# A change to a kernel

A Trainium2 kernel in raw Bass. Each change is traced through the code before it is run; then its result is given, and at the end why.

## The inputs

From the reference program:

~~~python
kernel_name = 'mk_cond_seq_d2_seqx_r2_dd6e07'
~~~

The reference program's inputs, by name, type and shape:

~~~text
x: float32 [8, 1024, 512]
cond_2048: float32 [8, 1024]
mask_BxS_ff1: float32 [8, 1024]
L0_cond_norm_w: float32 [512]
L0_cond_norm_b: float32 [512]
L0_cond_q_w: float32 [512, 512]
L0_cond_q_b: float32 [512]
L0_cond_k_w: float32 [512, 512]
L0_cond_k_b: float32 [512]
L0_cond_v_w: float32 [512, 512]
L0_cond_v_b: float32 [512]
L0_cond_emb_w: float32 [1024, 1024]
L0_cond_emb_b: float32 [1024]
L0_cond_sb_norm_w: float32 [512]
L0_cond_sb_norm_b: float32 [512]
L0_cond_out_w: float32 [512, 512]
L0_cond_out_b: float32 [512]
L1_cond_ln_g: float32 [512]
L1_cond_ln_b: float32 [512]
L1_cond_ada_w: float32 [1536, 1024]
L1_cond_ada_b: float32 [1536]
L1_cond_in_proj_w: float32 [2048, 512]
L1_cond_conv_w: float32 [1024, 4]
L1_cond_conv_b: float32 [1024]
L1_cond_x_proj_w: float32 [96, 1024]
L1_cond_dt_proj_w: float32 [1024, 64]
L1_cond_dt_proj_b: float32 [1024]
L1_cond_A_log: float32 [1024, 16]
L1_cond_D_param: float32 [1024]
L1_cond_out_proj_w: float32 [512, 1024]
~~~

## The kernel

This version passes the check below. Parts that the changes do not touch are left out, as marked.

~~~python
import numpy as np
from contextlib import ExitStack
import concourse.bass as bass
from concourse import mybir
from concourse.alu_op_type import AluOpType as ALU
F32 = mybir.dt.float32
F32R = mybir.dt.float32r
ACT = mybir.ActivationFunctionType
P = 128
B, T, D = 8, 1024, 512
H, HD = 16, 32
TE = 1024
DI, NS, DTR, DC = 1024, 16, 64, 4
XD = DTR + 2 * NS
NT = T // P
KD = D // P
KE = TE // P
ND = DI // P
HG = P // HD
G = D // P
TB = T // 512
DG = 2
DL = ND // DG
EPS = 1e-5
BIG = 1e6
TILES = HG * NT
HALF = NT // 2
SR = 4
M_LAG, T_LAG, A_LAG = 1, 3, 4
C_LAG = A_LAG + HALF - 1
Y_LAG = C_LAG + 1
PRO = 10
COLS = {}
# ... lines 34 to 38 left out
NPAR = _at
class Signal:
    def __init__(self, sem, per, first=0):
        self.sem, self.per, self.first = sem, per, first
    def reach(self, eng, b, n, alone=False):
        eng.wait_ge(self.sem, b * self.per + (n + self.first))
        if alone:
            eng.nop(nofuse=True)
def build(nc, x, condT, mask, params, q_w, k_w, v_w, v_b, emb_w, emb_b, out_w, out_b,
          adaT, ada_b, inT, xpT, dtT, D_row, opT, out):
    ctx = ExitStack()
    with ctx:
        def sb(name, shape):
            return ctx.enter_context(nc.sbuf_tensor(name, shape, F32))
        def sig(name, per, first=0):
            return Signal(ctx.enter_context(nc.semaphore(name)), per, first)
        b_rows = nc.dram_tensor("b_rows", (NS, T), F32).ap()
        gate_rows = nc.dram_tensor("gate_rows", (B, D), F32).ap()
        x1_keep = nc.dram_tensor("x1_keep", (P, NT * D), F32).ap()
        area_xT = sb("area_xT", [P, KD, T])
        area_w1 = sb("area_w1", [P, KD * T])
        area_w2 = sb("area_w2", [P, KD * T])
        area_u = sb("area_u", [P, ND * T])
        area_dt = sb("area_dt", [P, DL * T])
        area_h = sb("area_h", [P, 2 * DL * T])
        area_s = sb("area_s", [P, 4 * T])
        area_acc = sb("area_acc", [P, NT * DI])
        xdT = sb("xdT", [P, T])
        xT = area_xT
        X = area_u[:, 0:NT * D].rearrange("p (n d) -> p n d", n=NT)
        Y = area_u[:, NT * D:2 * NT * D].rearrange("p (n d) -> p n d", n=NT)
# ... lines 70 to 72 left out
        V = area_acc[:, 4 * T:5 * T].rearrange("p (m c) -> p m c", m=NT)
        mask_add = area_acc[:, 5 * T:6 * T]
        yT = area_acc[:, 6 * T:6 * T + 2 * P].rearrange("p (r c) -> p r c", r=2)
        q_stack = ctx.enter_context(nc.sbuf_tensor("q_stack", [P, 2, T], F32R))
        k_stack = ctx.enter_context(nc.sbuf_tensor("k_stack", [P, 2, T], F32R))
        PT = area_h[:, :].rearrange("p (r m c) -> p r m c", r=2, m=NT)
        S = area_s[:, 0:SR * T].rearrange("p (r t) -> p r t", r=SR)
# ... lines 80 to 84 left out
        wz = area_w1[:, :].rearrange("p (k c) -> p k c", k=KD)
        wp = area_w2[:, :].rearrange("p (k c) -> p k c", k=ND)
        U = area_u[:, :].rearrange("p (n t) -> p n t", n=ND)
        dT = area_dt[:, :].rearrange("p (n t) -> p n t", n=DL)
        hs = area_h[:, :].rearrange("p (r n t) -> p r n t", r=2, n=DL)
# ... lines 90 to 92 left out
        XW = T + 8
        xin = area_h[:, 0:2 * XW].rearrange("p (r t) -> p r t", r=2)
        cv = area_h[:, 2 * XW:2 * XW + 2 * T].rearrange("p (r t) -> p r t", r=2)
        dtmp = area_h[:, 0:DL * T].rearrange("p (r t) -> p r t", r=DL)
        wxp = area_h[:, 5 * T:5 * T + ND * XD].rearrange("p (k c) -> p k c", k=ND)
        D_bc = area_h[:, 6 * T:7 * T]
        sz = area_h[:, 0:2 * DI].rearrange("p (r d) -> p r d", r=2)
        ygT = area_h[:, 2 * DI:4 * DI].rearrange("p (r k c) -> p r k c", r=2, k=ND)
        res = area_h[:, 4 * DI:4 * DI + 2 * D].rearrange("p (r d) -> p r d", r=2)
        x1t = area_h[:, 4 * DI + 2 * D:4 * DI + 4 * D].rearrange("p (r d) -> p r d", r=2)
        par = sb("par", [P, NPAR])
        def col(name, i, n=1):
            at = COLS[name][0]
            return par[:, at + i:at + i + n]
        ident = sb("ident", [P, P])
        vb_bc = area_w2[:, 0:D]
        ob_bc = area_w2[:, D:2 * D]
        gate_bc = sb("gate_bc", [P, D])
        wdt = sb("wdt", [P, DI])
        C_nat = sb("C_nat", [P, NT, NS])
        negA = sb("negA", [P, ND * NS])
        gain0, shift0 = sb("gain0", [P, B * KD]), sb("shift0", [P, B * KD])
        gain1, shift1 = sb("gain1", [P, B * KD]), sb("shift1", [P, B * KD])
        stats = sb("stats", [P, NT, 6])
        mv = sb("mv", [P, NT, 2])
        rv = sb("rv", [P, NT])
        rstd = sb("rstd", [P, NT])
        nmr = sb("nmr", [P, NT])
        negmax = sb("negmax", [P, TILES])
        den = sb("den", [P, TILES])
        rden = sb("rden", [P, TILES])
        warm = sb("warm", [P, 1])
        emb_st = area_h[:, :].rearrange("p (k c) -> p k c", k=KE)
        ada_st = [area_acc[:, k * 3 * D:(k + 1) * 3 * D] if k < 5 else area_u[:, (k - 5) * 3 * D:(k - 4) * 3 * D]
                  for k in range(KE)]
        silu_c = area_dt[:, 0:KE * B].rearrange("p (k b) -> p k b", k=KE)
        condc = area_dt[:, KE * B:2 * KE * B].rearrange("p (k b) -> p k b", k=KE)
        erow = area_xT[0:B, :, :].rearrange("p k t -> p (k t)")[:, 0:5 * D]
        ebias = area_s[0:B, 0:5 * D]
# ... lines 132 to 134 left out
        ps = ctx.enter_context(nc.psum_tensor("ps", [P, 8, 512], F32))
        def banks(i, n=TB):
            return ps[:, i:i + n, :].rearrange("p a c -> p (a c)")
        s_par = sig("params_loaded", 0)
# ... lines 139 to 147 left out
        s_gate = sig("gate_stored", 0)
# ... lines 149 to 155 left out
        s_wz = sig("wz_loaded", 16)
        s_wp = sig("wp_loaded", 16)
        s_gbc = sig("gate_broadcast", 16)
        s_x1s = sig("x1_stored", 16)
        s_x1l = [sig(f"x1_tile_loaded{r}", 16 * NT // 2) for r in range(2)]
# ... lines 161 to 163 left out
        class Norm:
            def __init__(self, n):
                self.stats = sig(f"{n}_stats", NT)
                self.mv = sig(f"{n}_mean_var", NT)
                self.small = sig(f"{n}_small_steps", 3)
                self.rstd = sig(f"{n}_rstd", 1)
                self.xhat = sig(f"{n}_xhat", NT)
                self.tp = sig(f"{n}_transposed", 2 * KD)
                self.ready = sig(f"{n}_ready", 2 * KD)
# ... lines 173 to 208 left out
        s_dl = sig("dt_log", ND)
        s_dt = sig("dt_ready", ND)
        s_du = sig("dtu_ready", ND)
        UN = ND * NS
        s_dbu = sig("dbu_ready", UN, DL + 1)
        s_da = sig("da_ready", UN)
        s_h = sig("h_ready", UN, 2)
        s_ht = sig("h_transposed", DG * NS * NT, NT + 1)
        s_acc = sig("acc_added", DG * NS * NT, NT + 1)
        s_zp = sig("z_projected", NT, 1)
        s_sz = sig("silu_z_ready", NT)
        s_yg = sig("gated", NT, 1)
        s_ygt = sig("gated_transposed", NT)
        s_yge = sig("gatedT_ready", NT)
        s_o = sig("ssm_out_projected", NT, 1)
        s_og = sig("out_gated", NT, 1)
        s_oa = sig("out_ready", NT)
        block = ctx.enter_context(nc.Block())
        @block.sync
        def _(sp):
            for r in range(2):
                sp.sem_inc(s_out[r].sem, s_out[r].first)
                sp.sem_inc(s_stk[r].sem, s_stk[r].first)
            sp.dma_start(par[:, :], params).then_inc(s_par.sem, 16)
            sp.dma_start(condc, condT.rearrange("(k p) b -> p k b", p=P)).then_inc(s_par.sem, 16)
            sp.dma_start(ebias[:, 0:2 * D], emb_b.partition_broadcast(B)).then_inc(s_par.sem, 16)
            sp.dma_start(ebias[:, 2 * D:5 * D], ada_b.partition_broadcast(B)).then_inc(s_par.sem, 16)
            sp.dma_start(wdt[0:DTR, :], dtT).then_inc(s_par.sem, 16)
            for k in range(KE):
                sp.dma_start(emb_st[:, k, :], emb_w[k * P:(k + 1) * P, :]).then_inc(s_emb.sem, 16)
                sp.dma_start(ada_st[k], adaT[k * P:(k + 1) * P, :]).then_inc(s_emb.sem, 16)
            sp.wait_ge(s_erb.sem, 1)
            sp.dma_start(gate_rows, erow[:, 4 * D:5 * D]).then_inc(s_gate.sem, 16)
            sp.wait_ge(s_gate.sem, 16)
            sp.wait_ge(s_pro.sem, PRO)
            with sp.Fori(0, B) as b:
                s_o.reach(sp, b, 0, alone=True)
                with sp.Fori(0, G) as g:
                    s_qk.reach(sp, b, g * 2)
                    sp.dma_start(wq, q_w[:, bass.ds(g * P, P)].rearrange("(k p) c -> p k c", p=P)).then_inc(s_wqk.sem, 16)
                    sp.dma_start(wk, k_w[:, bass.ds(g * P, P)].rearrange("(k p) c -> p k c", p=P)).then_inc(s_wqk.sem, 16)
                    for j in range(HG):
                        s_sc.reach(sp, b, g * TILES + (j - 1) * NT)
# ... lines 252 to 260 left out
                s_vev.reach(sp, b, 2 * G)
                sp.dma_start(wx, inT[:, 0:DI].rearrange("(k p) c -> p k c", p=P)).then_inc(s_wx.sem, 16)
                s_av.reach(sp, b, G * HG * 2)
                sp.dma_start(wxp, xpT.rearrange("(k p) c -> p k c", p=P)).then_inc(s_xpd.sem, 16)
                sp.dma_start(D_bc, D_row.partition_broadcast(P)).then_inc(s_xpd.sem, 16)
                s_x1.reach(sp, b, NT)
                sp.dma_start(x1_keep, area_u[:, 0:NT * D]).then_inc(s_x1s.sem, 16)
                sp.dma_start(wz, inT[:, DI:2 * DI].rearrange("(k p) c -> p k c", p=P)).then_inc(s_wz.sem, 16)
                s_ip.reach(sp, b, ND)
                sp.dma_start(wp, opT.rearrange("(k p) c -> p k c", p=P)).then_inc(s_wp.sem, 16)
                s_xde.reach(sp, b, 1)
                sp.dma_start(b_rows, xdT[DTR:DTR + NS, :]).then_inc(s_bst.sem, 16)
                s_bst.reach(sp, b, 16, alone=True)
                for dg in range(DG):
                    with sp.Fori(0, NS // 2) as i:
                        for q in range(2):
                            s_dbu.reach(sp, b, i * (2 * DL) + DL * (dg * NS + q - 1))
                            sp.dma_start(bb[:, q, :], b_rows[bass.ds(i * 2 + q, 1), :].rearrange("a t -> (a t)")
                                         .partition_broadcast(P)).then_inc(s_bb[q].sem, 16)
                s_acc.reach(sp, b, DG * NS * NT)
                s_x1s.reach(sp, b, 16)
                for n in range(2):
                    sp.dma_start(x1t[:, n, :], x1_keep[:, n * D:(n + 1) * D]).then_inc(s_x1l[n].sem, 16)
                for n in range(NT):
                    s_oa.reach(sp, b, n + 1)
                    sp.dma_start(out[bass.ds(b, 1), n * P:(n + 1) * P, :].rearrange("a p d -> (a p) d"),
                                 res[:, n % 2, :]).then_inc(s_out[n % 2].sem, 16)
                    if n + 2 < NT:
                        sp.dma_start(x1t[:, n % 2, :], x1_keep[:, (n + 2) * D:(n + 3) * D]).then_inc(s_x1l[n % 2].sem, 16)
            for r in range(2):
                sp.wait_ge(s_out[r].sem, s_out[r].first + B * NT // 2 * 16)
        @block.gpsimd
        def _(pool):
            pool.sem_inc(s_dbu.sem, s_dbu.first)
            pool.memset(ident[:, :], 0.0).then_inc(s_ones.sem, 1)
            pool.wait_ge(s_ones.sem, 1)
            pool.memset(wdt[DTR:P, :], 0.0).then_inc(s_ones.sem, 1)
            pool.wait_ge(s_ones.sem, 2)
            pool.memset(xdT[XD:P, :], 0.0).then_inc(s_ones.sem, 1)
            pool.wait_ge(s_ones.sem, 3)
            pool.affine_select(out=ident[:, :], in_=ident[:, :], compare_op=ALU.not_equal, fill=1.0, base=0,
                               pattern=[[-1, P]], channel_multiplier=1).then_inc(s_ones.sem, 1)
            pool.wait_ge(s_pro.sem, PRO)
            pool.wait_ge(s_gate.sem, 16)
            with pool.Fori(0, B) as b:
                s_dbu.reach(pool, b, 0, alone=True)
                pool.dma_start(X, x[bass.ds(b, 1), :, :].rearrange("a (n p) d -> p (a n) d", p=P)).then_inc(s_x.sem, 16)
                s_yg.reach(pool, b, 0, alone=True)
                pool.dma_start(mask_add, mask[bass.ds(b, 1), :].rearrange("a t -> (a t)").partition_broadcast(P)
                             ).then_inc(s_mask.sem, 16)
                s_zp.reach(pool, b, 0, alone=True)
                pool.dma_start(wv, v_w.rearrange("(k p) c -> p k c", p=P)).then_inc(s_wvo.sem, 16)
                pool.dma_start(wo, out_w.rearrange("(k p) c -> p k c", p=P)).then_inc(s_wvo.sem, 16)
                s_o.reach(pool, b, 0, alone=True)
                pool.dma_start(vb_bc, v_b.partition_broadcast(P)).then_inc(s_wvo.sem, 16)
                pool.dma_start(ob_bc, out_b.partition_broadcast(P)).then_inc(s_wvo.sem, 16)
                s_og.reach(pool, b, 0, alone=True)
                pool.dma_start(gate_bc[:, :], gate_rows[bass.ds(b, 1), :].rearrange("a t -> (a t)").partition_broadcast(P)
                             ).then_inc(s_gbc.sem, 16)
                s_wvo.reach(pool, b, 64)
                for n in range(NT):
                    n0.xhat.reach(pool, b, NT)
                    pool.tensor_tensor(X[:, n, :], X[:, n, :], ob_bc[:, :], ALU.add).then_inc(s_xob.sem, 1)
                for dg in range(DG):
                    for dl in range(DL):
                        n = dg * DL + dl
                        s_dt.reach(pool, b, n + 1)
                        if n == 0:
                            s_ut.reach(pool, b, NT)
                        pool.tensor_tensor(U[:, n, :], U[:, n, :], dT[:, dl, :], ALU.mult).then_inc(s_du.sem, 1)
                    with pool.Fori(0, NS // 2) as i:
                        for q in range(2):
                            for dl in range(DL):
                                k = (dg * NS + q) * DL + dl
                                if q == 0:
                                    s_du.reach(pool, b, dg * DL + dl + 1)
                                if dl == 0:
                                    s_bb[q].reach(pool, b, i * 16 + 16 * (dg * NS // 2 + 1))
                                s_h.reach(pool, b, i * (2 * DL) + k - 1)
                                pool.tensor_tensor(dbu[:, dl % 2, :], U[:, dg * DL + dl, :], bb[:, q, :], ALU.mult
                                                   ).then_inc(s_dbu.sem, 1)
        @block.scalar
        def _(act):
            act.wait_ge(s_par.sem, 16 * 5)
            nc.scalar.activation(silu_c, condc, ACT.Silu).then_inc(s_silc.sem, 1)
            nc.scalar.activation(negA[:, :], col("alog", 0, ND * NS), ACT.Exp).then_inc(s_ea.sem, 1)
            def norm_act(N, b, gains, shifts, func):
                N.small.reach(act, b, 2)
                nc.scalar.activation(rstd[:, :], rv[:, :], ACT.Sqrt).then_inc(N.rstd.sem, 1)
                for hf in range(2):
                    for k in range(KD):
                        N.tp.reach(act, b, hf * KD + k + 1, alone=True)
                        nc.scalar.activation(xT[:, k, hf * 512:(hf + 1) * 512], ps[:, hf * KD + k, :], func,
                                             scale=gains(k), bias=shifts(k)).then_inc(N.ready.sem, 1)
            act.wait_ge(s_pro.sem, PRO)
            with act.Fori(0, B) as b:
                norm_act(n0, b, lambda k: col("nw", k), lambda k: col("nb", k), ACT.Identity)
                nc.scalar.activation(warm[:, :], negA[:, 0:1], ACT.Exp).then_inc(s_warm.sem, 1)
                with act.Fori(0, G) as g:
                    for i, (part, name) in enumerate(((q_part, "qb"), (k_part, "kb"))):
                        s_qk.reach(act, b, g * 2 + i + 1, alone=True)
                        if i == 0:
                            for r in range(2):
                                s_stk[r].reach(act, b, g * 256, alone=True)
                        nc.scalar.activation(part[0].bitcast(F32R), banks(2 * i), ACT.Identity,
                                             bias=par[:, bass.ds(g + COLS[name][0], 1)]).then_inc(s_hi.sem, 1)
                    for s in range(M_LAG, TILES + T_LAG):
                        t = s - M_LAG
# ... lines 369 to 373 left out
                        if t >= 0:
# ... lines 375 to 383 left out
                            nc.scalar.activation(PT[:, (t // HALF) % 2, HALF:NT, c * P:(c + 1) * P],
                                                 ps[:, 5, :].rearrange("p (m c) -> p m c", m=HALF),
                                                 ACT.Copy).then_inc(s_pa.sem, 1)
                norm_act(n1, b, lambda k: gain0[:, bass.ds(b * KD + k, 1)], lambda k: shift0[:, bass.ds(b * KD + k, 1)],
                         ACT.Silu)
# ... lines 389 to 391 left out
                for n in range(ND + 1):
                    if n < ND:
# ... lines 394 to 400 left out
                        nc.scalar.activation(cv[:, n % 2, :], banks(2 * (n % 4)), ACT.Identity,
                                             scale=col("cw", n * DC + DC - 1), bias=col("cb", n)).then_inc(s_c0.sem, 1)
                    m = n - 1
                    if m >= 0:
                        if m == 0:
                            s_x1s.reach(act, b, 16)
                        s_cv.reach(act, b, (DC - 1) * (m + 1))
                        nc.scalar.activation(U[:, m, :], cv[:, m % 2, :], ACT.Silu).then_inc(s_u.sem, 1)
                s_xd.reach(act, b, 1)
                nc.scalar.activation(xdT[0:XD, :], banks(0)[0:XD, :], ACT.Copy).then_inc(s_xde.sem, 1)
                for dg in range(DG):
                    for dl in range(DL):
                        s_dm.reach(act, b, dg * DL + dl + 1)
                        nc.scalar.activation(dtmp[:, dl, :], dtmp[:, dl, :], ACT.Exp).then_inc(s_de.sem, 1)
                    for dl in range(DL):
                        s_de.reach(act, b, dg * DL + dl + 1)
                        nc.scalar.activation(dtmp[:, dl, :], dtmp[:, dl, :], ACT.Ln, bias=1.0).then_inc(s_dl.sem, 1)
                    nc.scalar.activation(warm[:, :], negA[:, 0:1], ACT.Exp).then_inc(s_warm.sem, 1)
                    s_dt.reach(act, b, (dg + 1) * DL, alone=True)
                    with act.Fori(0, NS // 2) as i:
                        for q in range(2):
                            for dl in range(DL):
                                k = (dg * NS + q) * DL + dl
                                s_h.reach(act, b, i * (2 * DL) + k - 1, alone=True)
                                nc.scalar.activation(banks(2 * (dl % 2)), dT[:, dl, :], ACT.Exp,
                                                     scale=negA[:, bass.ds(i * 2 + ((dg * DL + dl) * NS + q), 1)]
                                                     ).then_inc(s_da.sem, 1)
                for s in range(NT + 1):
                    if s < NT:
                        s_zp.reach(act, b, s + 1)
                        if s >= 2:
                            s_yg.reach(act, b, s - 1)
                        elif s == 0:
                            s_acc.reach(act, b, DG * NS * NT)
                        nc.scalar.activation(sz[:, s % 2, :], banks(2 * (s % 2)), ACT.Silu).then_inc(s_sz.sem, 1)
                    t = s - 1
                    if t >= 0:
                        s_ygt.reach(act, b, t + 1)
                        if t >= 2:
                            s_o.reach(act, b, t - 1)
                        nc.scalar.activation(ygT[:, t % 2, :, :].rearrange("p k c -> p (k c)"), banks(4), ACT.Copy
                                             ).then_inc(s_yge.sem, 1)
        @block.vector
        def _(dve):
            v = nc.vector
            dve.sem_inc(s_h.sem, s_h.first)
            dve.sem_inc(s_acc.sem, s_acc.first)
            dve.sem_inc(s_yg.sem, s_yg.first)
            dve.sem_inc(s_og.sem, s_og.first)
            dve.wait_ge(s_er.sem, 1)
# ... lines 451 to 455 left out
            for scale_i, shift_i, w, bb_, gain, shift in ((0, 1, "sw", "sb", gain0, shift0), (3, 2, "lg", "lb", gain1, shift1)):
                def by_b(a):
                    return a[:, :].rearrange("p (b k) -> p k b", k=KD)
                def chan(name):
                    return col(name, 0, KD).unsqueeze(2).to_broadcast([P, KD, B])
                v.tensor_scalar_add(one_plus, ecol[:, scale_i], 1.0).then_inc(s_pro.sem, 1)
                dve.wait_ge(s_pro.sem, at + 1)
                v.tensor_tensor(by_b(gain), one_plus, chan(w), ALU.mult).then_inc(s_pro.sem, 1)
                v.tensor_tensor(prod, one_plus, chan(bb_), ALU.mult).then_inc(s_pro.sem, 1)
                dve.wait_ge(s_pro.sem, at + 3)
                v.tensor_tensor(by_b(shift), prod, ecol[:, shift_i], ALU.add).then_inc(s_pro.sem, 1)
                dve.wait_ge(s_pro.sem, at + 4)
                at += 4
            dve.wait_ge(s_ea.sem, 1)
            v.tensor_scalar_mul(negA[:, :], negA[:, :], -1.0).then_inc(s_pro.sem, 1)
            assert at + 1 == PRO
            dve.wait_ge(s_pro.sem, PRO)
            def norm_dve(N, b, src, arrived):
                for n in range(NT):
                    arrived(n)
# ... lines 476 to 484 left out
                v.scalar_tensor_tensor(out=nmr[:, :], in0=mv[:, :, 0], scalar=-1.0, in1=rstd[:, :],
                                       op0=ALU.mult, op1=ALU.mult).then_inc(N.small.sem, 1)
                N.small.reach(dve, b, 3)
                for n in range(NT):
                    v.tensor_scalar(xhat[:, n, :], src[:, n, :], rstd[:, n:n + 1], nmr[:, n:n + 1],
                                    ALU.mult, ALU.add).then_inc(N.xhat.sem, 1)
            with dve.Fori(0, B) as b:
                norm_dve(n0, b, X, lambda n: s_x.reach(dve, b, 16) if n == 0 else None)
                s_mask.reach(dve, b, 16)
                v.tensor_scalar(mask_add, mask_add, -1.0, BIG, ALU.add, ALU.mult).then_inc(s_madd.sem, 1)
                s_madd.reach(dve, b, 1)
                s_wvo.reach(dve, b, 64, alone=True)
                with dve.Fori(0, G) as g:
# ... lines 498 to 507 left out
                    v.tensor_tensor(V, V, par[:, bass.ds(b * NT + COLS["mask"][0], NT)].unsqueeze(2)
                                    .to_broadcast([P, NT, P]), ALU.mult).then_inc(s_vev.sem, 1)
                    for s in range(M_LAG, TILES + Y_LAG):
                        t = s - M_LAG
# ... lines 512 to 562 left out
                for n in range(ND):
                    s_c0.reach(dve, b, n + 1)
                    for i in range(DC - 1):
                        if i:
                            s_cv.reach(dve, b, (DC - 1) * n + i)
                        v.scalar_tensor_tensor(out=cv[:, n % 2, :], in0=xin[:, n % 2, i:i + T],
                                               scalar=col("cw", n * DC + i), in1=cv[:, n % 2, :],
                                               op0=ALU.mult, op1=ALU.add).then_inc(s_cv.sem, 1)
                s_ct.reach(dve, b, 1)
                v.tensor_copy(C_nat[:, :, :], banks(2).rearrange("p (n c) -> p n c", n=NT)[:, :, DTR + NS:XD]
                              ).then_inc(s_cn.sem, 1)
                s_xpd.reach(dve, b, 32)
                for n in range(NT):
                    s_ut.reach(dve, b, n + 1)
                    v.tensor_tensor(acc[:, n, :], banks(4 + 2 * (n % 2)), D_bc[:, :], ALU.mult).then_inc(s_ai.sem, 1)
                s_ai.reach(dve, b, NT)
                s_cn.reach(dve, b, 1)
                for dg in range(DG):
# ... lines 581 to 587 left out
                    for dl in range(DL):
                        n = dg * DL + dl
                        s_dl.reach(dve, b, n + 1)
                        v.scalar_tensor_tensor(out=dT[:, dl, :], in0=banks(2 * dl), scalar=col("dtb", n),
                                               in1=dtmp[:, dl, :], op0=ALU.add, op1=ALU.max).then_inc(s_dt.sem, 1)
                    s_dt.reach(dve, b, (dg + 1) * DL, alone=True)
                    def scan(r, q, dl):
                        k = (dg * NS + r) * DL + dl
                        s_da.reach(dve, b, k + 1)
                        s_dbu.reach(dve, b, k + 1)
                        if dl == 0:
                            s_ht.reach(dve, b, NT * (dg * NS + r - 1))
                        v.tensor_tensor_scan(out=hs[:, q, dl, :], data0=banks(2 * (dl % 2)), data1=dbu[:, dl % 2, :],
                                             initial=0.0, op0=ALU.mult, op1=ALU.add).then_inc(s_h.sem, 1)
                    def add(r, n):
                        k = (dg * NS + r) * NT + n
                        s_ht.reach(dve, b, k + 1)
                        s_acc.reach(dve, b, k + 1 - NT)
                        part = acc[:, n, dg * 512:(dg + 1) * 512]
                        c_col = C_nat[:, n, r:r + 1] if isinstance(r, int) else C_nat[:, n, bass.ds(r, 1)]
                        v.scalar_tensor_tensor(out=part, in0=ps[:, 4 + n % 4, :], scalar=c_col, in1=part,
                                               op0=ALU.mult, op1=ALU.add).then_inc(s_acc.sem, 1)
                    def scan_and_add(r, q):
                        for dl in range(DL):
                            scan(r, q, dl)
                            add(r - 1, 2 * dl)
                            add(r - 1, 2 * dl + 1)
# ... lines 615 to 624 left out
                for s in range(NT + 2):
                    if s < NT:
                        s_sz.reach(dve, b, s + 1)
                        v.tensor_tensor(acc[:, s, :], acc[:, s, :], sz[:, s % 2, :], ALU.mult).then_inc(s_yg.sem, 1)
                    t = s - 2
                    if t >= 0:
                        s_o.reach(dve, b, t + 1)
                        if t >= 2:
                            s_out[t % 2].reach(dve, b, 16 * (t // 2))
                        v.tensor_tensor(res[:, t % 2, :], ps[:, 6 + t % 2, :], gate_bc[:, :], ALU.mult
                                        ).then_inc(s_og.sem, 1)
                        s_og.reach(dve, b, t + 1)
                        s_x1l[t % 2].reach(dve, b, 16 * (t // 2 + 1))
                        v.tensor_tensor(res[:, t % 2, :], res[:, t % 2, :], x1t[:, t % 2, :], ALU.add
                                        ).then_inc(s_oa.sem, 1)
        @block.tensor
        def _(pe):
            pe.sem_inc(s_qk.sem, s_qk.first)
# ... lines 643 to 645 left out
            pe.sem_inc(s_o.sem, s_o.first)
            def mm(out, lhsT, rhs, k, last):
                return nc.tensor.matmul(out, lhsT, rhs, start=(k == 0), stop=(k == last))
            pe.wait_ge(s_silc.sem, 1)
# ... lines 650 to 660 left out
            last.then_inc(s_ec.sem, 1)
            def norm_pe(N, b):
                for hf in range(2):
                    N.xhat.reach(pe, b, (hf + 1) * HALF)
                    for k in range(KD):
                        for c in range(HALF):
                            last = nc.tensor.transpose(ps[:, hf * KD + k, c * P:(c + 1) * P],
                                                       xhat[:, hf * HALF + c, k * P:(k + 1) * P], ident[:, :])
                        last.then_inc(N.tp.sem, 1)
            with pe.Fori(0, B) as b:
# ... lines 671 to 759 left out
                for n in range(NT):
# ... lines 761 to 766 left out
                    if n == 1:
                        s_xde.reach(pe, b, 1)
                        for m in range(NT):
                            last = nc.tensor.transpose(ps[:, 2 + m // 4, (m % 4) * P:(m % 4 + 1) * P],
                                                       xdT[:, m * P:(m + 1) * P], ident[:, :])
                        last.then_inc(s_ct.sem, 1)
                s_cn.reach(pe, b, 1)
                s_ai.reach(pe, b, NT)
                for dg in range(DG):
                    if dg:
                        s_acc.reach(pe, b, dg * NS * NT)
                    for dl in range(DL):
                        n = dg * DL + dl
                        for th in range(TB):
                            last = mm(ps[:, 2 * dl + th, :], wdt[:, n * P:(n + 1) * P],
                                      xdT[:, th * 512:(th + 1) * 512], 0, 0)
                        last.then_inc(s_dp.sem, 1)
                    s_dt.reach(pe, b, (dg + 1) * DL, alone=True)
                    with pe.Fori(0, NS // 2) as i:
                        for q in range(2):
                            s_h.reach(pe, b, i * (2 * DL) + (dg * NS + q + 1) * DL)
                            for n in range(NT):
                                s_acc.reach(pe, b, i * (2 * NT) + (dg * NS + q) * NT + n - 3)
                                for dl in range(DL):
                                    last = nc.tensor.transpose(ps[:, 4 + n % 4, dl * P:(dl + 1) * P],
                                                               hs[:, q, dl, n * P:(n + 1) * P], ident[:, :])
                                last.then_inc(s_ht.sem, 1)
                s_acc.reach(pe, b, DG * NS * NT)
                s_wz.reach(pe, b, 16)
                for s in range(NT + 2):
                    if s < NT:
                        if s >= 2:
                            s_sz.reach(pe, b, s - 1)
                        for c in range(2):
                            for k in range(KD):
                                last = mm(ps[:, 2 * (s % 2) + c, :], xT[:, k, s * P:(s + 1) * P],
                                          wz[:, k, c * 512:(c + 1) * 512], k, KD - 1)
                        last.then_inc(s_zp.sem, 1)
                    t = s - 1
                    if 0 <= t < NT:
                        s_yg.reach(pe, b, t + 1)
                        if t >= 1:
                            s_yge.reach(pe, b, t)
                        for k in range(ND):
                            last = nc.tensor.transpose(ps[:, 4 + k // 4, (k % 4) * P:(k % 4 + 1) * P],
                                                       acc[:, t, k * P:(k + 1) * P], ident[:, :])
                        last.then_inc(s_ygt.sem, 1)
                    t = s - 2
                    if t >= 0:
                        s_yge.reach(pe, b, t + 1)
                        if t == 0:
                            s_wp.reach(pe, b, 16)
                        if t >= 2:
                            s_og.reach(pe, b, t - 1)
                        for k in range(ND):
                            last = mm(ps[:, 6 + t % 2, :], ygT[:, t % 2, k, :], wp[:, k, :], k, ND - 1)
                        last.then_inc(s_o.sem, 1)
    return nc
def kernel(**inputs):
    import concourse.bacc as bacc
    from concourse.bass_utils import run_bass_kernel_spmd
    def get(name):
        return np.asarray(inputs[name])
    def cols(a):
        return a.reshape(-1, P).T
    l0, l1 = "L0_cond_", "L1_cond_"
# ... lines 833 to 852 left out
    args = [nc.dram_tensor(name, a.shape, mybir.dt.from_np(a.dtype), kind="ExternalInput").ap()
            for name, a in arrays.items()]
    args.append(nc.dram_tensor("out", (B, T, D), F32, kind="ExternalOutput").ap())
# ... lines 856 to 859 left out
~~~

## The check

Each version is built for the chip and then run in the instruction-level simulator with its race detector on. The run must end, and the outputs must be finite and agree with the reference within bounds. A version can fail by a data race, a semaphore race, a deadlock, NaN or inf, wrong values, a read of memory that it has not written, or a refusal by the build. The simulator fills memory that was never written with NaN and refuses most reads of bytes that still belong to an earlier tile. The race detector takes semaphore waits and drains, with what follows from them, as order. Queue order serves between TensorE's matmuls and transposes, except in the row-tile case below; on another engine it does not order a compute instruction's write after an earlier compute instruction's read, whatever the distance. It also counts as data races, when nothing orders them, two engines on one PSUM bank and 32-partition quadrant, reads included; two matmuls from different row tiles of one tiling mode into one bank and quadrant; and two Pool instructions in which different Q7 cores both read or both write the same 16 partitions, the cores being counted from each operand's start partition. A wait on an engine's compute instruction covers its earlier compute instructions. Most reads of SBUF or PSUM bytes last written under another tensor's name are refused, padding included.

## Change 1, to the kernel above

~~~diff
--- before.py
+++ after.py
@@ -20,6 +20,7 @@
 G = D // P
 TB = T // 512
 DG = 2
+ZU = NT * 2
 DL = ND // DG
 EPS = 1e-5
 BIG = 1e6
@@ -55,6 +56,7 @@
         b_rows = nc.dram_tensor("b_rows", (NS, T), F32).ap()
         gate_rows = nc.dram_tensor("gate_rows", (B, D), F32).ap()
         x1_keep = nc.dram_tensor("x1_keep", (P, NT * D), F32).ap()
+        z_keep = nc.dram_tensor("z_keep", (P, NT * DI), F32).ap()
         area_xT = sb("area_xT", [P, KD, T])
         area_w1 = sb("area_w1", [P, KD * T])
         area_w2 = sb("area_w2", [P, KD * T])
@@ -100,6 +102,7 @@
         ygT = area_h[:, 2 * DI:4 * DI].rearrange("p (r k c) -> p r k c", r=2, k=ND)
         res = area_h[:, 4 * DI:4 * DI + 2 * D].rearrange("p (r d) -> p r d", r=2)
         x1t = area_h[:, 4 * DI + 2 * D:4 * DI + 4 * D].rearrange("p (r d) -> p r d", r=2)
+        gate_bc = area_h[:, 4 * DI + 4 * D:4 * DI + 5 * D]
         par = sb("par", [P, NPAR])
         def col(name, i, n=1):
             at = COLS[name][0]
@@ -107,7 +110,6 @@
         ident = sb("ident", [P, P])
         vb_bc = area_w2[:, 0:D]
         ob_bc = area_w2[:, D:2 * D]
-        gate_bc = sb("gate_bc", [P, D])
         wdt = sb("wdt", [P, DI])
         C_nat = sb("C_nat", [P, NT, NS])
         negA = sb("negA", [P, ND * NS])
@@ -122,6 +124,7 @@
         den = sb("den", [P, TILES])
         rden = sb("rden", [P, TILES])
         warm = sb("warm", [P, 1])
+        z_st = sb("z_st", [P, 512])
         emb_st = area_h[:, :].rearrange("p (k c) -> p k c", k=KE)
         ada_st = [area_acc[:, k * 3 * D:(k + 1) * 3 * D] if k < 5 else area_u[:, (k - 5) * 3 * D:(k - 4) * 3 * D]
                   for k in range(KE)]
@@ -215,7 +218,10 @@
         s_h = sig("h_ready", UN, 2)
         s_ht = sig("h_transposed", DG * NS * NT, NT + 1)
         s_acc = sig("acc_added", DG * NS * NT, NT + 1)
-        s_zp = sig("z_projected", NT, 1)
+        s_zp = sig("z_projected", ZU, 1)
+        s_zc = sig("z_copied", ZU)
+        s_zs = sig("z_stored", 16 * ZU, 1)
+        s_zl = [sig(f"z_tile_loaded{r}", 16 * NT // 2) for r in range(2)]
         s_sz = sig("silu_z_ready", NT)
         s_yg = sig("gated", NT, 1)
         s_ygt = sig("gated_transposed", NT)
@@ -229,6 +235,7 @@
             for r in range(2):
                 sp.sem_inc(s_out[r].sem, s_out[r].first)
                 sp.sem_inc(s_stk[r].sem, s_stk[r].first)
+            sp.sem_inc(s_zs.sem, s_zs.first)
             sp.dma_start(par[:, :], params).then_inc(s_par.sem, 16)
             sp.dma_start(condc, condT.rearrange("(k p) b -> p k b", p=P)).then_inc(s_par.sem, 16)
             sp.dma_start(ebias[:, 0:2 * D], emb_b.partition_broadcast(B)).then_inc(s_par.sem, 16)
@@ -277,16 +284,27 @@
                             s_dbu.reach(sp, b, i * (2 * DL) + DL * (dg * NS + q - 1))
                             sp.dma_start(bb[:, q, :], b_rows[bass.ds(i * 2 + q, 1), :].rearrange("a t -> (a t)")
                                          .partition_broadcast(P)).then_inc(s_bb[q].sem, 16)
-                s_acc.reach(sp, b, DG * NS * NT)
-                s_x1s.reach(sp, b, 16)
+                s_acc.reach(sp, b, DG * NS * NT, alone=True)
+                s_x1s.reach(sp, b, 16, alone=True)
+                s_zs.reach(sp, b, 16 * ZU, alone=True)
+                def load_z(n):
+                    sp.dma_start(sz[:, n % 2, :], z_keep[:, n * DI:(n + 1) * DI]).then_inc(s_zl[n % 2].sem, 16)
+                def load_x1(n):
+                    sp.dma_start(x1t[:, n % 2, :], x1_keep[:, n * D:(n + 1) * D]).then_inc(s_x1l[n % 2].sem, 16)
                 for n in range(2):
-                    sp.dma_start(x1t[:, n, :], x1_keep[:, n * D:(n + 1) * D]).then_inc(s_x1l[n].sem, 16)
+                    load_z(n)
+                    load_x1(n)
+                sp.dma_start(gate_bc, gate_rows[bass.ds(b, 1), :].rearrange("a t -> (a t)").partition_broadcast(P)
+                             ).then_inc(s_gbc.sem, 16)
                 for n in range(NT):
+                    if n + 2 < NT:
+                        s_yg.reach(sp, b, n + 1)
+                        load_z(n + 2)
                     s_oa.reach(sp, b, n + 1)
                     sp.dma_start(out[bass.ds(b, 1), n * P:(n + 1) * P, :].rearrange("a p d -> (a p) d"),
                                  res[:, n % 2, :]).then_inc(s_out[n % 2].sem, 16)
                     if n + 2 < NT:
-                        sp.dma_start(x1t[:, n % 2, :], x1_keep[:, (n + 2) * D:(n + 3) * D]).then_inc(s_x1l[n % 2].sem, 16)
+                        load_x1(n + 2)
             for r in range(2):
                 sp.wait_ge(s_out[r].sem, s_out[r].first + B * NT // 2 * 16)
         @block.gpsimd
@@ -301,7 +319,6 @@
             pool.affine_select(out=ident[:, :], in_=ident[:, :], compare_op=ALU.not_equal, fill=1.0, base=0,
                                pattern=[[-1, P]], channel_multiplier=1).then_inc(s_ones.sem, 1)
             pool.wait_ge(s_pro.sem, PRO)
-            pool.wait_ge(s_gate.sem, 16)
             with pool.Fori(0, B) as b:
                 s_dbu.reach(pool, b, 0, alone=True)
                 pool.dma_start(X, x[bass.ds(b, 1), :, :].rearrange("a (n p) d -> p (a n) d", p=P)).then_inc(s_x.sem, 16)
@@ -314,9 +331,6 @@
                 s_o.reach(pool, b, 0, alone=True)
                 pool.dma_start(vb_bc, v_b.partition_broadcast(P)).then_inc(s_wvo.sem, 16)
                 pool.dma_start(ob_bc, out_b.partition_broadcast(P)).then_inc(s_wvo.sem, 16)
-                s_og.reach(pool, b, 0, alone=True)
-                pool.dma_start(gate_bc[:, :], gate_rows[bass.ds(b, 1), :].rearrange("a t -> (a t)").partition_broadcast(P)
-                             ).then_inc(s_gbc.sem, 16)
                 s_wvo.reach(pool, b, 64)
                 for n in range(NT):
                     n0.xhat.reach(pool, b, NT)
@@ -352,6 +366,7 @@
                         N.tp.reach(act, b, hf * KD + k + 1, alone=True)
                         nc.scalar.activation(xT[:, k, hf * 512:(hf + 1) * 512], ps[:, hf * KD + k, :], func,
                                              scale=gains(k), bias=shifts(k)).then_inc(N.ready.sem, 1)
+            act.wait_ge(s_gate.sem, 16)
             act.wait_ge(s_pro.sem, PRO)
             with act.Fori(0, B) as b:
                 norm_act(n0, b, lambda k: col("nw", k), lambda k: col("nb", k), ACT.Identity)
@@ -417,28 +432,40 @@
                         nc.scalar.activation(dtmp[:, dl, :], dtmp[:, dl, :], ACT.Ln, bias=1.0).then_inc(s_dl.sem, 1)
                     nc.scalar.activation(warm[:, :], negA[:, 0:1], ACT.Exp).then_inc(s_warm.sem, 1)
                     s_dt.reach(act, b, (dg + 1) * DL, alone=True)
-                    with act.Fori(0, NS // 2) as i:
-                        for q in range(2):
-                            for dl in range(DL):
-                                k = (dg * NS + q) * DL + dl
-                                s_h.reach(act, b, i * (2 * DL) + k - 1, alone=True)
-                                nc.scalar.activation(banks(2 * (dl % 2)), dT[:, dl, :], ACT.Exp,
-                                                     scale=negA[:, bass.ds(i * 2 + ((dg * DL + dl) * NS + q), 1)]
-                                                     ).then_inc(s_da.sem, 1)
+                    def decay(r, z_unit):
+                        for dl in range(DL):
+                            k = (dg * NS + r) * DL + dl
+                            s_h.reach(act, b, k - 1, alone=True)
+                            a_col = r + (dg * DL + dl) * NS
+                            a_col = negA[:, a_col:a_col + 1] if isinstance(r, int) else negA[:, bass.ds(a_col, 1)]
+                            nc.scalar.activation(banks(2 * (dl % 2)), dT[:, dl, :], ACT.Exp, scale=a_col
+                                                 ).then_inc(s_da.sem, 1)
+                            if dl == 0 and z_unit is not None:
+                                keep_z(z_unit)
+                    def keep_z(u):
+                        k = u + dg * NS // 2
+                        s_zp.reach(act, b, k + 1, alone=True)
+                        s_zs.reach(act, b, k * 16, alone=True)
+                        nc.scalar.activation(z_st[:, :], ps[:, 7, :], ACT.Copy).then_inc(s_zc.sem, 1)
+                        s_zc.reach(act, b, k + 1, alone=True)
+                        cols = slice(k * 512, (k + 1) * 512) if isinstance(k, int) else bass.ds(k * 512, 512)
+                        act.dma_start(z_keep[:, cols], z_st[:, :]).then_inc(s_zs.sem, 16)
+                    decay(0, None)
+                    decay(1, None)
+                    with act.Fori(0, NS // 2 - 1) as i:
+                        decay(i * 2 + 2, None)
+                        decay(i * 2 + 3, i)
+                    keep_z(NS // 2 - 1)
                 for s in range(NT + 1):
                     if s < NT:
-                        s_zp.reach(act, b, s + 1)
-                        if s >= 2:
-                            s_yg.reach(act, b, s - 1)
-                        elif s == 0:
-                            s_acc.reach(act, b, DG * NS * NT)
-                        nc.scalar.activation(sz[:, s % 2, :], banks(2 * (s % 2)), ACT.Silu).then_inc(s_sz.sem, 1)
+                        s_zl[s % 2].reach(act, b, 16 * (s // 2 + 1))
+                        nc.scalar.activation(sz[:, s % 2, :], sz[:, s % 2, :], ACT.Silu).then_inc(s_sz.sem, 1)
                     t = s - 1
                     if t >= 0:
                         s_ygt.reach(act, b, t + 1)
                         if t >= 2:
                             s_o.reach(act, b, t - 1)
-                        nc.scalar.activation(ygT[:, t % 2, :, :].rearrange("p k c -> p (k c)"), banks(4), ACT.Copy
+                        nc.scalar.activation(ygT[:, t % 2, :, :].rearrange("p k c -> p (k c)"), banks(2 * (t % 2)), ACT.Copy
                                              ).then_inc(s_yge.sem, 1)
         @block.vector
         def _(dve):
@@ -605,7 +632,7 @@
                         s_acc.reach(dve, b, k + 1 - NT)
                         part = acc[:, n, dg * 512:(dg + 1) * 512]
                         c_col = C_nat[:, n, r:r + 1] if isinstance(r, int) else C_nat[:, n, bass.ds(r, 1)]
-                        v.scalar_tensor_tensor(out=part, in0=ps[:, 4 + n % 4, :], scalar=c_col, in1=part,
+                        v.scalar_tensor_tensor(out=part, in0=ps[:, 4 + n % 3, :], scalar=c_col, in1=part,
                                                op0=ALU.mult, op1=ALU.add).then_inc(s_acc.sem, 1)
                     def scan_and_add(r, q):
                         for dl in range(DL):
@@ -631,7 +658,7 @@
                         s_o.reach(dve, b, t + 1)
                         if t >= 2:
                             s_out[t % 2].reach(dve, b, 16 * (t // 2))
-                        v.tensor_tensor(res[:, t % 2, :], ps[:, 6 + t % 2, :], gate_bc[:, :], ALU.mult
+                        v.tensor_tensor(res[:, t % 2, :], ps[:, 6 + t % 2, :], gate_bc, ALU.mult
                                         ).then_inc(s_og.sem, 1)
                         s_og.reach(dve, b, t + 1)
                         s_x1l[t % 2].reach(dve, b, 16 * (t // 2 + 1))
@@ -775,43 +802,46 @@
                 for dg in range(DG):
                     if dg:
                         s_acc.reach(pe, b, dg * NS * NT)
+                        s_zc.reach(pe, b, dg * NS // 2)
                     for dl in range(DL):
                         n = dg * DL + dl
                         for th in range(TB):
                             last = mm(ps[:, 2 * dl + th, :], wdt[:, n * P:(n + 1) * P],
                                       xdT[:, th * 512:(th + 1) * 512], 0, 0)
                         last.then_inc(s_dp.sem, 1)
-                    s_dt.reach(pe, b, (dg + 1) * DL, alone=True)
-                    with pe.Fori(0, NS // 2) as i:
-                        for q in range(2):
-                            s_h.reach(pe, b, i * (2 * DL) + (dg * NS + q + 1) * DL)
-                            for n in range(NT):
-                                s_acc.reach(pe, b, i * (2 * NT) + (dg * NS + q) * NT + n - 3)
-                                for dl in range(DL):
-                                    last = nc.tensor.transpose(ps[:, 4 + n % 4, dl * P:(dl + 1) * P],
-                                                               hs[:, q, dl, n * P:(n + 1) * P], ident[:, :])
-                                last.then_inc(s_ht.sem, 1)
+                    s_dt.reach(pe, b, (dg + 1) * DL)
+                    if dg == 0:
+                        s_wz.reach(pe, b, 16)
+                    for r in range(dg * NS, (dg + 1) * NS):
+                        s_h.reach(pe, b, (r + 1) * DL)
+                        for n in range(NT):
+                            s_acc.reach(pe, b, r * NT + n - (2 if n >= 3 else (1, 1, 4)[n]))
+                            for dl in range(DL):
+                                last = nc.tensor.transpose(ps[:, 4 + n % 3, dl * P:(dl + 1) * P],
+                                                           hs[:, r % 2, dl, n * P:(n + 1) * P], ident[:, :])
+                            last.then_inc(s_ht.sem, 1)
+                            if n in ((3, 5), (1, 3))[r % 2]:
+                                k = 2 * (r % 2) + (n >= (5, 3)[r % 2])
+                                u = r // 2
+                                if k == 0 and u:
+                                    s_zc.reach(pe, b, u)
+                                last = mm(ps[:, 7, :], xT[:, k, (u // 2) * P:(u // 2 + 1) * P],
+                                          wz[:, k, (u % 2) * 512:(u % 2 + 1) * 512], k, KD - 1)
+                                if k == KD - 1:
+                                    last.then_inc(s_zp.sem, 1)
                 s_acc.reach(pe, b, DG * NS * NT)
-                s_wz.reach(pe, b, 16)
-                for s in range(NT + 2):
-                    if s < NT:
-                        if s >= 2:
-                            s_sz.reach(pe, b, s - 1)
-                        for c in range(2):
-                            for k in range(KD):
-                                last = mm(ps[:, 2 * (s % 2) + c, :], xT[:, k, s * P:(s + 1) * P],
-                                          wz[:, k, c * 512:(c + 1) * 512], k, KD - 1)
-                        last.then_inc(s_zp.sem, 1)
-                    t = s - 1
-                    if 0 <= t < NT:
+                s_zc.reach(pe, b, ZU)
+                for s in range(NT + 1):
+                    t = s
+                    if t < NT:
                         s_yg.reach(pe, b, t + 1)
-                        if t >= 1:
-                            s_yge.reach(pe, b, t)
+                        if t >= 2:
+                            s_yge.reach(pe, b, t - 1)
                         for k in range(ND):
-                            last = nc.tensor.transpose(ps[:, 4 + k // 4, (k % 4) * P:(k % 4 + 1) * P],
+                            last = nc.tensor.transpose(ps[:, 2 * (t % 2) + k // 4, (k % 4) * P:(k % 4 + 1) * P],
                                                        acc[:, t, k * P:(k + 1) * P], ident[:, :])
                         last.then_inc(s_ygt.sem, 1)
-                    t = s - 2
+                    t = s - 1
                     if t >= 0:
                         s_yge.reach(pe, b, t + 1)
                         if t == 0:
~~~

### Trace

1. Hunks in order.
- `ZU = NT * 2` = 16; DRAM `z_keep` [128, 8192].
- `gate_bc` moves to `area_h` columns 6144..6655; its own tensor goes; `z_st` [128, 512] is added.
- `s_zp` period becomes 16; `s_zc`, `s_zs` (first 1) and `s_zl[2]` are new.
- SP increments `s_zs` once; tail loads of `sz`, `x1t` and `gate_bc` follow three waits.
- Pool loses its `s_gate` and `s_og` waits and the gate DMA; ACT gains the `s_gate` wait.
- ACT: `decay`/`keep_z` replace the exp loop; Silu runs in place on loaded `sz`; ygT is copied from `banks(2 * (t % 2))`.
- DVE: `add` reads bank `4 + n % 3`; `gate_bc` is used directly.
- PE: the r loop is unrolled, the z projection is interleaved into bank 7, and the tail is shortened.

2. Space and legality. `gate_bc` gave up 2048 bytes per partition and `z_st` takes 2048, so the total is unchanged. 6656 is below the 8192 columns of `area_h`. ACT reads PSUM and writes SBUF, then issues a plain DMA from SBUF to DRAM; the Trainium skill's DMA page allows plain DMAs from ACT. Each z matmul covers 512 fp32 columns, one bank.

3. Do three banks hold the transposes safely? PE waits for `r * NT + n - (2 if n >= 3 else (1, 1, 4)[n])`. For n=0 (bank 4) the last user is n=6 of r-1, needing 8r-1 adds: matches. For n=1 (bank 5) it is n=7, needing 8r: matches. For n=2 (bank 6) it is n=5, needing 8r-2: matches. For n=3 it is n=0 of the same r, needing 8r+1: matches; n=7 needs 8r+5 after n=4: matches. At r=0 the smallest target is -2, and `first` = 9 keeps it non-negative. `hs[:, r % 2]` agrees with the old q, since NS is even.

4. Is the z unit complete and correctly indexed? For even r, n=3 gives k=0 and n=5 gives k=1. For odd r, n=1 gives k=2 and n=3 gives k=3. So unit u = r // 2 accumulates k=0..3 over r=2u, 2u+1, and `s_zp` rises at the last. Units run 0..15. u=0 uses tokens 0..127, columns 0..511; u=15 uses tokens 896..1023, columns 512..1023. The store column 512u equals (u//2)·1024 + (u%2)·512, which `load_z(n)` reads as n·1024. The group stays open in bank 7 while transposes go to banks 4..6. The Trainium skill's PSUM page says a first matmul clears bits only in its own bank, so the partial sum survives.

5. Bank 7 ownership. At u=0 no `s_zc` wait stands, but bank 7 last held the dt projection, which DVE consumed before `s_dt` reached 4, and PE waits `s_dt`. For u>0, `s_zc.reach(pe, b, u)` orders the k=0 write after ACT's copy. At dg=1 the dt projection uses bank 7 again, after `s_zc.reach(pe, b, 8)`. In the tail `s_zc.reach(pe, b, ZU)` precedes output bank 7, and `s_acc` 256 covers bank 6.

6. Can ACT, PE and DVE lock up? ACT runs decay(0), decay(1), then r=2i+2 and 2i+3, with `keep_z(i)` after dl=0 of 2i+3. Take u=0: ACT waits for PE at r=1, n=3, which needs add(1,0). DVE issues scan(2,0) just before that add. scan(2,0) needs decay(2, dl=0), already issued, and the transposes of r=0, whose n=7 needs add(0,4), after scan(1,2); its decay is issued too. Nothing needs decay(3,1).
Next PE at r=2, n=3 waits `s_zc` 1, supplied by `keep_z(0)`, whose preceding decay(3,0) needs only `s_h` 11, scan(2,2). DVE reaches scan(2,2) after adds (1,0..3), whose transposes precede r=2 on PE. Middle u=3: decay(9,0) needs scan(8,2), the same shape. The last unit, k=7, needs PE r=15, n=3, hence add(15,0). That closing add of dg=0 lies in the omitted DVE lines, but its old form also had to bring `s_acc` to 128 for PE. ACT issues `keep_z(7)` before the dg=1 steps, and PE then meets `s_zc` 8.

7. `z_st` and `s_zs`. Before copy k, `s_zs` must reach 256b + 16k + 1. With the one SP increment, k=0 needs 1 and k=1 needs 17, so a full 16 from store 0 is required. Only one store is in flight. The DMA waits `s_zc` k+1, so it reads finished bytes. SP waits 256b + 257 before `load_z`. Next-batch stores to `z_keep` follow ACT's own `s_zl` waits for every load. The starting 1 of `s_zp` sits in PE's partly omitted increments; its `first` is unchanged.

8. `sz` slots. load_z(0) and (1) follow `s_acc` 256, and every add waited `s_ht`, so `hs` is fully read. ACT waits `s_zl[s % 2]` at 16(s//2+1): s=0 16, s=2 32, s=7 64, the period. `load_z(n + 2)` waits `s_yg` n+1, when DVE has read the slot and hence ACT has finished with it. Could SP's in-order wait on `s_oa` block load 3? It follows `s_oa` 1, which needs PE mm 0 after transpose 1. That needs `s_yg` 2, satisfied by tile 1. DVE's s=2 multiply needs load 2, issued before the `s_oa` 1 wait. Load 7 likewise waits `s_oa` 5, which needs tile 6, already issued. No cycle.

9. Tail PSUM. t=0 uses banks 0,1, t=1 banks 2,3, and t=2 returns to 0,1 after `s_yge` 1. ACT reads the matching pair. PE mm t waits `s_yge` t+1. ACT's ygT slot reuse keeps `s_o` t-1. Transpose t=7 waits `s_yge` 6, which frees banks 2,3 from t=5.

10. Early overwrite of `acc` by the next mask load? Pool waits for all eight `s_yg`; `mask_add` is tile 5. Before gating tile 7, DVE waited `s_o` 5, that is mm 4, which PE issues at s=5 after transpose 5. It stays ordered. `wv`/`wo` wait for 16(b+1)+1 at the next batch, all sixteen z units, so `wz` is no longer read.

11. Removed waits. Pool's `s_gate` indirectly protected `erow` in `area_xT` from ACT; ACT now has `act.wait_ge(s_gate.sem, 16)` itself. SP waited `s_gate` before `gate_rows` is read. `s_og` on Pool guarded only `gate_bc`; the new load follows `s_acc` 256, and DVE waits each `s_og` before the area is reused.

12. Where does DVE wait for `s_gbc`? The line is among omitted DVE lines. Before the scan it would stall against the later load; directly before the tail loop it is right. No printed line shows a fault there.

13. Weighing: the riskiest new access is PE accumulating into bank 7 while ACT copies it, and `s_zc.reach(pe, b, u)` together with the `s_zp` wait closes it. The cross-engine waits form no cycle. The unseen `s_gbc` wait is the remaining doubt. The forecast is a pass.

Verdict before the run: it passes the check (chance of passing: 81 in 100).

### Result

The version passed the check.

## Why change 1 passed

A near version deadlocked:

~~~text
DeadlockException: Deadlock detected!
simulate(): machine quiescent with 10 timeline(s) still parked — deadlock:
  Core 0: ACT waits for SP, SP waits for DVE, DVE waits for ACT.
  The program has branches, so an instruction said to be still to come may never run.
  Core 0: ACT is stuck at I-1790 (Activation, kernel.py:457): z_tile_loaded0 (Sem197) is 16 and must be >= 32. SP I-286 (DMACopy, kernel.py:291) adds 16 on each pass of its loop, and SP is stuck in that loop at I-7805; 3 more instructions would add to it.
[cut]
~~~

From that version to this one:

~~~diff
--- before.py
+++ after.py
@@ -288,17 +288,22 @@
                 s_x1s.reach(sp, b, 16, alone=True)
                 s_zs.reach(sp, b, 16 * ZU, alone=True)
-                def load_tile(n):
+                def load_z(n):
                     sp.dma_start(sz[:, n % 2, :], z_keep[:, n * DI:(n + 1) * DI]).then_inc(s_zl[n % 2].sem, 16)
+                def load_x1(n):
                     sp.dma_start(x1t[:, n % 2, :], x1_keep[:, n * D:(n + 1) * D]).then_inc(s_x1l[n % 2].sem, 16)
-                load_tile(0)
-                load_tile(1)
+                for n in range(2):
+                    load_z(n)
+                    load_x1(n)
                 sp.dma_start(gate_bc, gate_rows[bass.ds(b, 1), :].rearrange("a t -> (a t)").partition_broadcast(P)
                              ).then_inc(s_gbc.sem, 16)
                 for n in range(NT):
+                    if n + 2 < NT:
+                        s_yg.reach(sp, b, n + 1)
+                        load_z(n + 2)
                     s_oa.reach(sp, b, n + 1)
                     sp.dma_start(out[bass.ds(b, 1), n * P:(n + 1) * P, :].rearrange("a p d -> (a p) d"),
                                  res[:, n % 2, :]).then_inc(s_out[n % 2].sem, 16)
                     if n + 2 < NT:
-                        load_tile(n + 2)
+                        load_x1(n + 2)
             for r in range(2):
                 sp.wait_ge(s_out[r].sem, s_out[r].first + B * NT // 2 * 16)
~~~

The easiest place to break was the tail's circular use of the two `sz` slots. Silu of tile 2 needs `s_zl[0]` at 16·(2//2+1) = 32, so tile 2 must be loaded into slot 0. DVE adds out tile 0 (`s_oa` 1) only in its s=2 pass, after `s_sz.reach(dve, b, s + 1)` has asked for that Silu. Tile 2's z load, if it stands behind `s_oa` 1, can therefore never be issued.

The near version had that order: `load_tile(n + 2)`, holding the z load too, came after `s_oa.reach(sp, b, n + 1)`. Its message fits: ACT at `z_tile_loaded0` 16, needing 32, waits for SP, SP for DVE, DVE for ACT. The three further increments it names are tiles 2, 4 and 6.

Here `s_yg.reach(sp, b, n + 1)` and `load_z(n + 2)` precede the `s_oa` wait. Gating tile 0 needs only load 0, and is also the last read of slot 0, so that wait still protects the overwrite. Later trips hold too: load 7 sits behind `s_oa` 5, made in DVE's s=6 pass, which needs load 6, already issued. `load_x1` may stay behind `s_oa`, since the x1 slot is read by that very add.

The rule comes from the code and the message: SP meets its waits in program order, so no load may stand behind a wait that needs its own result.

The trace in hindsight. The forecast was right. Step 8 decided it: it asked whether SP's wait on `s_oa` could block a later z load and ran loads 2, 3 and 7, which is the near version's cycle. Step 6's last unit and step 12's `s_gbc` wait rested on left-out DVE lines, and step 10's claim about `wv`, `wo` and `wz` on the left-out views of `wv` and `wo`. The pass settles for the simulator that none of these fails; it says nothing about the chip.

To carry over. When a tail loop's inputs become DMA loads on a queue that also stores results, run the first slot reuse by hand: the load for tile n+2 must not stand behind a completion wait that the consumer reaches only after using tile n+2.
